# A change to a kernel

A Trainium2 kernel in raw Bass. Each change is traced through the code before it is run; then its result is given, and at the end why.

## The inputs

From the reference program:

~~~python
kernel_name = 'mk_vit_tower_postln_d1_tok_img1024_r4_32d1c8'
~~~

The reference program's inputs, by name, type and shape:

~~~text
x: float32 [16, 3, 96, 96]
L0_tok_ln1_w: float32 [768]
L0_tok_W: float32 [256, 768]
L0_tok_ln2_w: float32 [256]
L0_attn_Wq: float32 [2048, 256]
L0_attn_Wk: float32 [2048, 256]
L0_attn_Wv: float32 [2048, 256]
L0_attn_Wo: float32 [256, 2048]
L0_attn_lambda_q1: float32 [8, 128]
L0_attn_lambda_k1: float32 [8, 128]
L0_attn_lambda_q2: float32 [8, 128]
L0_attn_lambda_k2: float32 [8, 128]
L0_attn_rms_scale: float32 [256]
L0_ffn_Wg: float32 [256, 8]
L0_ffn_W1: float32 [8, 256, 352]
L0_ffn_W2: float32 [8, 256, 352]
L0_ffn_W3: float32 [8, 352, 256]
L0_ffn_Ws1: float32 [256, 704]
L0_ffn_Ws2: float32 [256, 704]
L0_ffn_Ws3: float32 [704, 256]
~~~

## The kernel

This version passes the check below. Parts that the changes do not touch are left out, as marked.

~~~python
from contextlib import ExitStack
import concourse.bass as bass
from concourse import mybir
F32 = mybir.dt.float32
F32R = mybir.dt.float32r
U32 = mybir.dt.uint32
BF16 = mybir.dt.bfloat16
ACT = mybir.ActivationFunctionType
ALU = mybir.AluOpType
AX_X = mybir.AxisListType.X
P = 128
IMAGES = 16
IMG_TOK = 36
TOK = IMAGES * IMG_TOK
TILES = 5
TROWS = [min(P, TOK - P * t) for t in range(TILES)]
D = 256
DC = D // P
# ... lines 19 to 21 left out
HALF = TOK // 2
GRP = 3 * IMG_TOK
F_BANK = (6, 7, 6, 7, 6)
GRPS = -(-HALF // GRP)
GROWS = [min(GRP, HALF - GRP * g) for g in range(GRPS)]
# ... lines 27 to 37 left out
STEPS = 2 * CHUNKS
EARLY = STEPS - 2
XW = D + 2
# ... lines 41 to 50 left out
def build(nc, x, tokw, consts, pe_tab, g2, wqk, wv, wo, ident_d, masks, wg, tri_d, route_d, s12, s3, w12, w3, wexp, out):
    ctx = ExitStack()
    with ctx:
        def sb(name, shape, dt=F32, home=ctx):
            return home.enter_context(nc.sbuf_tensor(name, shape, dt))
        def sem(name):
            return ctx.enter_context(nc.semaphore(name))
# ... lines 58 to 70 left out
        hx = sb("hx", [P, TILES, XW])
        h = hx[:, :, 1:1 + D]
# ... lines 73 to 87 left out
        both = sb("both", [P, TILES, EXPERTS], BF16)
        rconst = sb("rconst", [P, OVER * EXPERTS + EXPERTS * (EXPERTS + 1) + MORE * (EXPERTS - 1)])
        limits = rconst[:, 0:OVER * EXPERTS].rearrange("p (e j) -> p e j", j=OVER)
        before = rconst[:, OVER * EXPERTS:OVER * EXPERTS + EXPERTS * (EXPERTS + 1)].rearrange("p (e f) -> p e f", f=EXPERTS + 1)
# ... lines 92 to 95 left out
        pos = sb("pos", [P, 2 * TILES], U32)
# ... lines 97 to 103 left out
        with ExitStack() as first:
# ... lines 105 to 111 left out
            zero = sb("zero", [P, XW], home=first)
# ... lines 113 to 115 left out
        with ExitStack() as second:
            hT = [sb(f"hT{i}", [P, DC, TOK], F32R, home=second) for i in range(2)]
            qkT = sb("qkT", [P, 4, HALF], home=second)
# ... lines 119 to 131 left out
            aT = sb("aT", [GRP, HALF], home=second)
            axT = [sb(f"axT{i}", [P, DC, HALF], F32R, home=second) for i in range(2)]
            oT = [sb(f"oT{i}", [P, 2, DC, TOK], F32R, home=second) for i in range(2)]
            sq = sb("sq", [P, DC, HALF], home=second)
            sqs = sb("sqs", [P, 2, TOK], home=second)
        h2T = [sb(f"h2T{i}", [P, DC, TOK], F32R) for i in range(2)]
        sil = sb("sil", [P, 2, HALF])
        hraw = sb("hraw", [P, 2, HALF])
        hh = [sb(f"hh{i}", [P, 2, HALF], F32R) for i in range(2)]
        yT = sb("yT", [P, DC, TOK])
        xrow = sb("xrow", [P, X_RING, XW])
# ... lines 143 to 156 left out
        ps = ctx.enter_context(nc.psum_tensor("ps", [P, 8, 512], F32))
        h_dram = nc.dram_tensor("h_scratch", (TOK, D), F32, kind="Internal").ap()
        xs_dram = nc.dram_tensor("slot_scratch", (SLOTS, XW), F32, kind="Internal").ap()
        xs_flat = xs_dram.rearrange("s d -> (s d)").unsqueeze(1)
# ... lines 161 to 231 left out
        h2_ready = sem("h2_ready")
# ... lines 233 to 238 left out
        diff_ready = sem("diff_ready")
        index_ready = sem("index_ready")
        exp_ready = sem("exp_ready")
        weight_part = sem("weight_part")
        hi_12 = sem("hi_12")
        lo_12 = sem("lo_12")
        lo_12b = sem("lo_12b")
        hi_3 = sem("hi_3")
        lo_3 = sem("lo_3")
        pe_up = sem("pe_up")
        act_sil = sem("act_sil")
        dve_h = sem("dve_h")
        act_h = sem("act_h")
        dve_hl = sem("dve_hl")
        pe_dn = sem("pe_dn")
        y_first = sem("y_first")
        y_second = sem("y_second")
        pe_yt = sem("pe_yt")
        y_tok = sem("y_tok")
        stat4 = sem("stat4")
        y_done = sem("y_done")
        iota_ready = sem("iota_ready")
        picked = sem("picked")
        pe_rank = sem("pe_rank")
        placing = sem("placing")
        nearing = sem("nearing")
        pos_ready = sem("pos_ready")
# ... lines 266 to 271 stand in the diff
        we_hi = sem("we_hi")
        we_lo = sem("we_lo")
        pe_eu = sem("pe_eu")
        e_sil = sem("e_sil")
        e_hid = sem("e_hid")
        pe_eh = sem("pe_eh")
        e_hT = sem("e_hT")
        pe_ey = sem("pe_ey")
        y_row = sem("y_row")
        slot_ready = sem("slot_ready")
        diag_ready = sem("diag_ready")
        pe_rows = sem("pe_rows")
        pe_sum = sem("pe_sum")
        ld_we = sem("ld_we")
        ld_xr = [sem(f"ld_xr{i}") for i in range(X_RING)]
        ys_stored = [sem(f"ys_stored{i}") for i in range(3)]
        ld_y = [sem(f"ld_y{t}") for t in range(TILES)]
        ld_x = [sem(f"ld_x{t}") for t in range(TILES)]
        ld_qk = [sem(f"ld_qk{i}") for i in range(2)]
        ld_v = sem("ld_v")
        ld_o = sem("ld_o")
        ld_12 = [sem(f"ld_12_{i}") for i in range(2)]
        ld_3 = [sem(f"ld_3_{i}") for i in range(2)]
        block = ctx.enter_context(nc.Block())
        def tcols(t):
            return slice(P * t, P * t + TROWS[t])
        def part(at, n):
            return slice(at, at + n) if isinstance(at, int) else bass.ds(at, n)
# ... lines 300 to 302 left out
        def _(sp):
            for t in range(TILES):
                sp.dma_start(xr[0:TROWS[t], t, :], x[P * t:P * t + TROWS[t], :]).then_inc(ld_x[t], 16)
# ... lines 306 to 320 left out
            for t in range(TILES):
                sp.wait_ge(h_ready, t + 1)
                sp.dma_start(h_dram[P * t:P * t + TROWS[t], :], h[0:TROWS[t], t, :]).then_inc(h_stored, 16)
# ... lines 324 to 332 left out
            sp.wait_ge(mem_ready, 1)
            sp.dma_start(xs_dram.rearrange("(r p) d -> p r d", p=P),
                         zero[:, :].unsqueeze(1).broadcast_to([P, SLOT_TILES, XW])).then_inc(xs_zero, 16)
            def load_expert(e):
                sp.dma_start(we[:, EW * e:EW * e + EW], wexp[e, :, :]).then_inc(ld_we, 16)
            for hd in range(1, HEADS):
                if hd + 1 < HEADS:
                    sp.wait_ge(lo_qk, hd)
                    sp.dma_start(qk_raw[:, (hd + 1) % 2, :], wqk[hd + 1, :, :]).then_inc(ld_qk[(hd + 1) % 2], 16)
                sp.wait_ge(lo_v, hd)
                sp.dma_start(v_raw[:], wv[hd, :, :]).then_inc(ld_v, 16)
                sp.wait_ge(lo_o, hd)
                sp.dma_start(o_raw[:], wo[hd, :, :]).then_inc(ld_o, 16)
                if hd == 1:
                    sp.wait_ge(wg_split, 2)
                    sp.wait_ge(pe_z, TILES)
                    sp.wait_ge(xs_zero, 16)
                load_expert(hd - 1)
            load_expert(EXPERTS - 1)
            for c in range(2, CHUNKS):
                sp.wait_ge(*((lo_12, c - 1) if c < 4 else (lo_12b, c - 3)))
                sp.dma_start(r12[:, c % 2, :, :, :], w12[c - 1, :, :]).then_inc(ld_12[c % 2], 16)
                sp.wait_ge(lo_3, c - 1)
# ... lines 356 to 362 stand in the diff
                sp.wait_ge(pe_x, j + 1)
                sp.wait_ge(slot_ready, j + 1)
                load_rows(j + X_RING)
            for r in range(3):
                sp.wait_ge(ys_stored[r], 16 * len(range(r, SLOT_TILES, 3)))
            choices = ys_dram[0:2 * TOK, :].rearrange("(i n) d -> n i d", i=2)
            for t in range(TILES):
                sp.dma_start(ygot[0:TROWS[t], :, t, :], choices[P * t:P * t + TROWS[t], :, :]).then_inc(ld_y[t], 16)
            for t in range(TILES):
                sp.wait_ge(y_done, t + 1)
                sp.dma_start(out[P * t:P * t + TROWS[t], :], h[0:TROWS[t], t, :]).then_inc(out_stored, 16)
            sp.wait_ge(out_stored, 16 * TILES)
        def mm3(o, lhs, rhs, first, last):
            nc.tensor.matmul(o, lhs[0], rhs[0], start=first, stop=False)
            nc.tensor.matmul(o, lhs[0], rhs[1], start=False, stop=False)
            return nc.tensor.matmul(o, lhs[1], rhs[0], start=False, stop=last)
        @block.tensor
        def _(pe):
            def keep_busy(n, bank):
                for _ in range(n):
                    nc.tensor.matmul(ps[:, bank, 0:P], ones[:, :], ones[:, :], start=True, stop=True)
            pe.wait_ge(mem_ready, 1)
            keep_busy(16, 7)
            pe.wait_ge(ld_ident, 16)
            def patch_transposes(t):
                n = TROWS[t]
# ... lines 389 to 396 left out
            def token_product(t):
                n = TROWS[t]
# ... lines 399 to 407 left out
            def h_transposes(t):
                n = TROWS[t]
# ... lines 410 to 435 left out
            def project(u, it, j):
                hd, hs, bank = u // 2, (u // 2) % 2, j
# ... lines 438 to 447 left out
                cols = slice(HALF * (u % 2), HALF * (u % 2) + HALF)
                for k in range(DC):
                    l = mm3(ps[:, bank, 0:HALF], [a[:, hs, c0 + k * D:c0 + k * D + P] for a in qks],
# ... lines 451 to 491 left out
            def values(u, it):
# ... lines 493 to 495 left out
                for e in range(DC):
# ... lines 497 to 500 left out
                    for k in range(DC):
                        if e == 0:
                            pe.wait_ge(dve_ax, 2 * u + k + 1 + 8 * it)
                        l = mm3(ps[:, 2 + e, 0:HALF], [a[:, hs, k * D + P * e:k * D + P * e + P] for a in vs],
                                [a[:, k, :] for a in axT], k == 0, k == DC - 1)
                    l.then_inc(pe_o, 1)
            def sum_squares(hd, t, bank):
                return nc.tensor.matmul(ps[0:TROWS[t], bank, t:t + 1], sqs[:, hd % 2, tcols(t)], ones[:, 0:1],
# ... lines 509 to 516 left out
            def output_tile(hd, t, bank):
                for k in range(DC):
                    l = mm3(ps[0:TROWS[t], bank, 0:D], [a[:, hd % 2, k, tcols(t)] for a in oT],
                            [a[:, hd % 2, k * D:k * D + D] for a in os_], k == 0, k == DC - 1)
                l.then_inc(pe_f, 1)
            def output_tiles(hd, it, tiles):
                for t in tiles:
# ... lines 524 to 528 left out
                    elif t == 1:
# ... lines 530 to 591 left out
            def h2_transposes(t):
                n = TROWS[t]
                pe.wait_ge(h2_ready, t + 1)
# ... lines 595 to 617 left out
            def up(v, it=0, halves=(0, 1)):
                c, cs, m = v // 2, (v // 2) % 2, up_rows(v // 2)
                cols = slice(HALF * (v % 2), HALF * (v % 2) + HALF)
# ... lines 621 to 624 left out
                if v >= 2 and v not in (EARLY, EARLY + 1):
                    pe.wait_ge(act_sil, v - 1 + 4 * it)
                for i in halves:
                    if v == EARLY:
                        pe.wait_ge(e_sil, SLOT_TILES - 1 + i)
                    elif v == EARLY + 1:
                        pe.wait_ge(e_hid, SLOT_TILES - 1 + i)
                    elif v >= 2 and i == 1:
                        pe.wait_ge(dve_h, v - 1 + 4 * it)
                    for k in range(DC):
                        l = mm3(ps[0:m, 2 * (v % 2) + i, 0:HALF], [a[:, cs, i, k, 0:m] for a in w12s],
                                [a[:, k, cols] for a in h2T], k == 0, k == DC - 1)
                    l.then_inc(pe_up, 1)
            def down(v, it=0):
# ... lines 639 to 642 left out
                for k in range(DC):
                    l = mm3(ps[:, 4 + 2 * (v % 2) + k, 0:HALF], [a[0:m, cs, P * k:P * k + P] for a in w3s],
                            [a[0:m, v % 2, :] for a in hh], c == 0, v >= EARLY - 2)
                l.then_inc(pe_dn, 1)
            def route(t):
# ... lines 648 to 651 left out
                for k in (0, 1):
                    hi = (ps[0:TROWS[t], 7, o:o + 2 * EXPERTS], h2T[0][:, k, tcols(t)], wgs[:, k, :])
                    lo = (ps[0:TROWS[t], 7, o:o + EXPERTS], h2T[1][:, k, tcols(t)], wgs[:, k, 0:EXPERTS])
# ... lines 655 to 657 left out
            def ranks():
                pe.wait_ge(picked, 2)
                for t in range(TILES + 1):
                    o = ps[:, 7, P + EXPERTS * t:P + EXPERTS * t + EXPERTS]
                    for q in range(min(t + 1, TILES)):
                        n = TROWS[q]
                        l = nc.tensor.matmul(o, (trib if q == t else onesb)[0:n, :], both[0:n, q, :],
                                             start=q == 0, stop=q == min(t, TILES - 1))
                l.then_inc(pe_rank, 1)
            up(0, 0, (0,))
            route(0)
            h2_transposes(4)
            for t in range(1, TILES):
                route(t)
            up(0, 0, (1,))
            up(1)
            ranks()
            up(2)
            down(0)
            up(3)
            pe.wait_ge(pos_ready, 1)
            down(1)
            for v in range(4, EARLY):
# ... lines 681 to 691 stand in the diff
                for k in range(DC):
                    l = nc.tensor.transpose(ps[:, bank, P * k:P * k + P], xrow[:, j % X_RING, 1 + P * k:1 + P * k + P],
                                            ident[:, :])
                l.then_inc(pe_x, 1)
            def expert_of(j):
                if j < EXPERTS:
                    return j
                return pe.value_load(owner[0:1, j - EXPERTS:j - EXPERTS + 1], min_val=0, max_val=EXPERTS - 1)
            def expert_up(j, i):
                if i == 0:
                    pe.wait_ge(x_col, j + 1)
                    pe.wait_ge(we_lo, 2 * (j + 1))
                    if j >= 2:
                        pe.wait_ge(e_sil, j - 1)
                else:
                    if j == 0:
                        pe.wait_ge(act_sil, EARLY)
                    elif j == 1:
                        pe.wait_ge(y_tok, TILES)
                    else:
                        pe.wait_ge(e_hid, j - 1)
                for k in range(DC):
                    c = (2 * i + k) * HID
# ... lines 715 to 718 left out
                pe.wait_ge(e_hid, j + 1)
                if j == 0:
                    pe.wait_ge(y_tok, 1)
                else:
                    pe.wait_ge(e_hT, j)
                for c in range(HCH):
                    m = min(P, HID - P * c)
                    l = nc.tensor.transpose(ps[0:m, 4, P * c:P * c + P], ehid[:, j % 2, P * c:P * c + m], ident[:, :])
                l.then_inc(pe_eh, 1)
            def expert_down(j, e):
                pe.wait_ge(e_hT, j + 1)
                if j == 0:
                    pe.wait_ge(y_tok, 3)
                else:
                    pe.wait_ge(y_row, j)
                for c in range(HCH):
                    m = min(P, HID - P * c)
                    l = nc.tensor.matmul(ps[:, 6, 0:D], ehT[0:m, j % 2, c, :],
                                         we[0:m, part(e * EW + UPW + c * D, D)], start=c == 0, stop=c == HCH - 1)
                l.then_inc(pe_ey, 1)
            def shared_rows(t):
                n = TROWS[t]
                if t == 0:
# ... lines 742 to 748 stand in the diff
            down(EARLY - 2)
# ... lines 750 to 760 stand in the diff
            for j in range(1, SLOT_TILES):
                e = e_next
                expert_up(j, 0)
                hidden_transposes(j - 1)
                expert_up(j, 1)
                if j + 1 < SLOT_TILES:
                    x_transposes(j + 1)
                    if j + 1 == EXPERTS:
                        pe.wait_ge(owner_ready, 1)
                    e_next = expert_of(j + 1)
                expert_down(j - 1, e_last)
                e_last = e
            hidden_rows = [a[:, :, :].rearrange("p a n -> p (a n)") for a in hh]
            def rows_down(c, t):
                n = TROWS[t]
                if t == 0:
                    pe.wait_ge(lo_3, c + 1)
                pe.wait_ge(dve_hl, 2 * c + (1 if t < 2 else 2))
                l = mm3(ps[0:n, ROW_BANK[t], 0:D], [a[:, tcols(t)] for a in hidden_rows], [a[:, c % 2, :] for a in w3s],
                        False, False)
                l.then_inc(pe_rows, 1)
            def row_bank_free(t):
                if t == 0:
                    pe.wait_ge(x_col, SLOT_TILES)
                elif t == 1:
                    pe.wait_ge(y_tok, TILES)
                elif t == 2:
                    pe.wait_ge(e_hT, SLOT_TILES)
                elif t == 3:
                    pe.wait_ge(y_row, SLOT_TILES)
                else:
                    pe.wait_ge(*((act_sil, STEPS - 1) if EARLY < STEPS else (e_sil, SLOT_TILES)))
            def residual(t):
                n = TROWS[t]
                row_bank_free(t)
                nc.tensor.matmul(ps[0:n, ROW_BANK[t], 0:D], ident[0:n, 0:n], h[0:n, t, :], start=True, stop=False)
            def add_results(t):
                n = TROWS[t]
# ... lines 799 to 806 left out
            up(EARLY, 0, (0,))
            hidden_transposes(SLOT_TILES - 1)
            up(EARLY, 0, (1,))
            expert_down(SLOT_TILES - 1, e_last)
            up(EARLY + 1)
# ... lines 812 to 823 left out
        def _(act):
            def copy(o, i, scale=1.0):
                return nc.scalar.activation(o, i, ACT.Copy, scale=scale)
            def patch_apply(t):
                n = TROWS[t]
# ... lines 829 to 831 left out
            def patches_hi(t):
                n = TROWS[t]
                for b in range(2):
                    act.wait_ge(pe_t, 2 * t + b + 1)
                    copy(xT[0][:, 3 * b:3 * b + 3, tcols(t)],
                         ps[:, 2 * (t % 2) + b, 0:384].rearrange("p (k n) -> p k n", k=3)[:, :, 0:n]).then_inc(act_t, 1)
            def h_hi(t):
                n = TROWS[t]
                act.wait_ge(pe_ht, t + 1)
                copy(hT[0][:, :, tcols(t)],
# ... lines 842 to 844 left out
            for k in range(KC):
                copy(tws[0][:, k, :], tw[:, k, :], gam1[:, k:k + 1]).then_inc(tw_hi, 1)
# ... lines 847 to 852 left out
            copy(qks[0][:, 0, :], qk_raw[:, 0, :]).then_inc(hi_qk, 1)
# ... lines 854 to 862 left out
            def proj_copy(u, it, j):
                act.wait_ge(pe_q, 4 * u + j + 1 + 16 * it)
                copy(qkT[:, j, :], ps[:, j, 0:HALF]).then_inc(act_q, 1)
            def attn_hi(u, it):
                act.wait_ge(pe_pt, u + 1 + 4 * it)
                copy(aT[:], ps[0:GRP, 6, 0:HALF]).then_inc(act_pt, 1)
# ... lines 869 to 871 left out
            def ax_hi(u, it):
                for k in range(DC):
                    act.wait_ge(pe_ax, 2 * u + k + 1 + 8 * it)
                    copy(axT[0][:, k, :], ps[:, k, 0:HALF]).then_inc(act_ax, 1)
            def o_hi(u, it, e):
                act.wait_ge(pe_o, 2 * u + e + 1 + 8 * it)
                copy(oT[0][:, (u // 2) % 2, e, HALF * (u % 2):HALF * (u % 2) + HALF], ps[:, 2 + e, 0:HALF],
# ... lines 879 to 881 left out
                nc.scalar.activation(sq[:, e, :], ps[:, 2 + e, 0:HALF], ACT.Square).then_inc(act_o, 1)
            def step(s, it=0):
# ... lines 884 to 892 left out
                if s % 2 == 0 and s < UNITS:
# ... lines 894 to 897 left out
                    copy(vs[0][:, hd % 2, :], v_raw[:]).then_inc(hi_v, 1)
                if 1 <= s <= UNITS:
                    ax_hi(s - 1, it)
                if s % 2 == 1 and (s + 3) // 2 < HEADS:
# ... lines 902 to 905 left out
                    copy(qks[0][:, hd % 2, :], qk_raw[:, hd % 2, :]).then_inc(hi_qk, 1)
# ... lines 907 to 909 left out
                if s % 2 == 0 and s < UNITS:
# ... lines 911 to 913 left out
                    copy(os_[0][:, hd % 2, :], o_raw[:]).then_inc(hi_o, 1)
# ... lines 915 to 919 left out
            copy(qks[0][:, 1, :], qk_raw[:, 1, :]).then_inc(hi_qk, 1)
# ... lines 921 to 937 left out
            def h2_hi(t):
                n = TROWS[t]
                act.wait_ge(pe_h2t, t + 1)
                copy(h2T[0][:, :, tcols(t)],
# ... lines 942 to 944 left out
            def silu(v, it=0):
                m = up_rows(v // 2)
                act.wait_ge(pe_up, 2 * v + 1 + 8 * it)
                if v >= 2:
                    act.wait_ge(dve_h, v - 1 + 4 * it)
                nc.scalar.activation(sil[0:m, v % 2, :], ps[0:m, 2 * (v % 2), 0:HALF], ACT.Silu).then_inc(act_sil, 1)
            def hidden_hi(v, it=0):
                m = up_rows(v // 2)
                act.wait_ge(dve_h, v + 1 + 4 * it)
                if v >= EARLY + 2:
                    act.wait_ge(pe_rows, 3 if v == EARLY + 2 else TILES)
                elif v >= 2:
                    act.wait_ge(pe_dn, v - 1 + 4 * it)
                copy(hh[0][0:m, v % 2, :], hraw[0:m, v % 2, :]).then_inc(act_h, 1)
            def act_expert(j):
                if j < EXPERTS:
                    return j
                if j == EXPERTS:
                    act.wait_ge(owner_ready, 1)
                return act.value_load(owner[0:1, j - EXPERTS:j - EXPERTS + 1], min_val=0, max_val=EXPERTS - 1)
            def weights_hi(j, e):
                if j == 0:
                    act.wait_ge(ld_we, 16 * EXPERTS)
                if j >= W_RING:
                    act.wait_ge(pe_eu, 2 * (j - W_RING + 1))
                copy(weu[0][:, j % W_RING, :], we[:, part(e * EW, UPW)]).then_inc(we_hi, 1)
            def split12_hi(c):
                act.wait_ge(pe_up, 4 * (c - 1))
                act.wait_ge(ld_12[c % 2], 16 * (c // 2 + 1))
                copy(w12s[0][:, c % 2, :, :, :], r12[:, c % 2, :, :, :]).then_inc(hi_12, 1)
            def split3_hi(c):
                act.wait_ge(pe_dn, 2 * (c - 1))
                act.wait_ge(ld_3[c % 2], 16 * (c // 2 + 1))
                copy(w3s[0][:, c % 2, :], r3[:, c % 2, :]).then_inc(hi_3, 1)
            def columns_hi(j):
                act.wait_ge(pe_x, j + 1)
# ... lines 981 to 990 stand in the diff
                if v + 1 < EARLY:
                    silu(v + 1)
                hidden_hi(v)
                if v == EARLY - 1:
                    columns_hi(0)
                if v == 1:
                    act.wait_ge(ld_3[1], 16)
                    copy(w3s[0][:, 1, :], r3[:, 1, :]).then_inc(hi_3, 1)
                elif v % 2 == 1 and v < EARLY - 1:
                    split3_hi(v // 2 + 1)
# ... lines 1001 to 1009 stand in the diff
                    act.wait_ge(e_hid, j - 1)
                nc.scalar.activation(esil[:, j % 2, :], ps[:, j % 2, 0:HID], ACT.Silu).then_inc(e_sil, 1)
            def hidden_columns(j):
                act.wait_ge(pe_eh, j + 1)
                if j >= 2:
                    act.wait_ge(pe_ey, j - 1)
                m = HID - 2 * P
                copy(ehT[:, j % 2, 0:2, :], ps[:, 4, 0:2 * P].rearrange("p (c n) -> p c n", c=2))
                copy(ehT[0:m, j % 2, 2, :], ps[0:m, 4, 2 * P:3 * P]).then_inc(e_hT, 1)
            def gate(t):
                if t == 0:
                    act.wait_ge(weight_part, 3)
                copy(diag[:, 0, t, :], ident[:, :], prb[:, t, 2:3])
                copy(diag[:, 1, t, :], ident[:, :], prb[:, t, 3:4]).then_inc(diag_ready, 1)
            for j in range(SLOT_TILES):
                expert_silu(j)
                if j >= 1:
                    hidden_columns(j - 1)
                if 1 <= j < SLOT_TILES - 1:
                    columns_hi(j + 1)
                if j + W_RING < SLOT_TILES:
                    weights_hi(j + W_RING, e_hi)
                if j + W_RING + 1 < SLOT_TILES:
# ... lines 1033 to 1037 left out
            silu(EARLY)
            hidden_columns(SLOT_TILES - 1)
            hidden_hi(EARLY)
            for v in range(EARLY + 1, STEPS):
                silu(v)
                if v > EARLY + 1:
# ... lines 1044 to 1046 left out
        def _(dve):
# ... lines 1048 to 1054 left out
            for c in (0, XW - 1):
# ... lines 1056 to 1069 left out
            def patch_norm(t):
                n = TROWS[t]
# ... lines 1072 to 1077 left out
            def patches_lo(t):
                n = TROWS[t]
# ... lines 1080 to 1085 left out
            def token_stats(t):
                n = TROWS[t]
# ... lines 1088 to 1092 left out
            def token_norm(t):
                n = TROWS[t]
# ... lines 1095 to 1101 left out
                V.scalar_tensor_tensor(h[0:n, t, :], h[0:n, t, :], rstd[0:n, t:t + 1], pet[0:n, t, :],
                                       ALU.mult, ALU.add).then_inc(h_ready, 1)
            def h_lo(t):
                n = TROWS[t]
# ... lines 1106 to 1122 left out
            V.tensor_scalar(nlam[:], nlam[:], -LAMBDA_INIT, None, ALU.add).then_inc(lam_ready, 1)
# ... lines 1124 to 1138 left out
            def row_max(u, it):
# ... lines 1140 to 1144 left out
                for j in range(2):
                    l = V.tensor_tensor(m_view[:, j, :, :], s_view[:, j, :, :],
                                        mask[:].unsqueeze(1).broadcast_to([GRP, GRPS, GRP]), ALU.add)
# ... lines 1148 to 1156 left out
            def row_sum(u, it):
                dve.wait_ge(act_exp, u + 1 + 4 * it)
                V.tensor_reduce(ssum[:], prob[:], AX_X, ALU.add).then_inc(dve_sum, 1)
# ... lines 1160 to 1162 left out
            def lambda_scale(u, it):
                dve.wait_ge(dve_rec, u + 1 + 4 * it)
                lam = nlam[0:GRP, u // 2:u // 2 + 1] if isinstance(it, int) else nlam[0:GRP, bass.ds(u // 2 + 2 * it, 1)]
                V.tensor_scalar(rsum[:, GRPS:2 * GRPS], rsum[:, GRPS:2 * GRPS], lam, None, ALU.mult).then_inc(dve_r, 1)
            def weigh_first():
# ... lines 1168 to 1171 left out
                V.tensor_tensor(attn[:], prob[:, 0:GRPS, :], prob[:, GRPS:2 * GRPS, :], ALU.add).then_inc(attn_ready, 1)
            def add_tile(t, bank):
                n = TROWS[t]
                V.scalar_tensor_tensor(h[0:n, t, :], ps[0:n, bank, 0:D], rinv[0:n, t:t + 1], h[0:n, t, :],
                                       ALU.mult, ALU.add).then_inc(dve_f, 1)
# ... lines 1177 to 1184 left out
            def mean_squares(rows, cols, bank):
                c = 1.0 / (OUT_C * OUT_C)
                return V.tensor_scalar(ms[0:rows, cols], ps[0:rows, bank, cols], c / D, EPS * c, ALU.mult, ALU.add)
            def ax_lo(u, it):
                for k in range(DC):
                    dve.wait_ge(act_ax, 2 * u + k + 1 + 8 * it)
                    V.tensor_tensor(axT[1][:, k, :], ps[:, k, 0:HALF], axT[0][:, k, :].bitcast(F32),
                                    ALU.subtract).then_inc(dve_ax, 1)
            def o_lo(u, it, halves=(0, 1)):
                cols = slice(HALF * (u % 2), HALF * (u % 2) + HALF)
                for e in halves:
                    dve.wait_ge(act_o, 2 * u + e + 1 + 8 * it)
                    V.scalar_tensor_tensor(oT[1][:, (u // 2) % 2, e, cols], ps[:, 2 + e, 0:HALF], rms[:, e:e + 1],
# ... lines 1198 to 1250 left out
            def split3_hi(c, it=0):
                m = up_rows(c)
                if c >= 2:
                    dve.wait_ge(pe_dn, 2 * (c - 1) + 4 * it)
# ... lines 1255 to 1261 left out
            def row_stats(t):
                n = TROWS[t]
                V.bn_stats(bns[0:n, t, 0, :], h[0:n, t, :]).then_inc(stat3, 1)
            def row_mean(t):
                n = TROWS[t]
                dve.wait_ge(stat3, 2 * t + 1)
                V.bn_aggr(mv[0:n, t, :], bns[0:n, t, 0, :]).then_inc(stat3, 1)
            def normalise(t):
                n = TROWS[t]
                dve.wait_ge(rstd3, t + 1)
                V.tensor_scalar(h[0:n, t, :], h[0:n, t, :], mv[0:n, t, 0:1], rstd[0:n, t:t + 1],
                                ALU.subtract, ALU.mult).then_inc(h2_ready, 1)
            def h2_lo(t):
                n = TROWS[t]
# ... lines 1276 to 1344 left out
            def route_top():
# ... lines 1346 to 1350 left out
                V.tensor_tensor(logit[:, 0:4, :], parts[:, 0:4, 0:EXPERTS], logit[:, 0:4, :], ALU.add)
                V.tensor_tensor(logit[0:64, 4, :], parts[0:64, 4, 0:EXPERTS], logit[0:64, 4, :],
                                ALU.add).then_inc(logit_ready, 1)
# ... lines 1354 to 1364 left out
            def route_picks():
                dve.wait_ge(iota_ready, 1)
# ... lines 1367 to 1373 left out
                V.tensor_tensor(both[:], pick[:, 0, :, :], pick[:, 1, :, :], ALU.add).then_inc(picked, 1)
            def route_places():
# ... lines 1376 to 1378 left out
                near, near_at, far, far_at = (rank[:, q, :, :] for q in range(4))
                shape = [P, 2, TILES, EXPERTS]
                V.tensor_tensor(over[:], counts.unsqueeze(2).broadcast_to([P, EXPERTS, OVER]), limits, ALU.is_gt).then_inc(placing, 1)
                for i in range(2):
                    l = V.tensor_tensor(place[:, i, :, :], pick[:, i, :, :], ranks, ALU.mult)
                l.then_inc(nearing, 1)
                dve.wait_ge(placing, 1)
                V.tensor_reduce(ntile[:, 0:EXPERTS], over[:], AX_X, ALU.add).then_inc(placing, 1)
                dve.wait_ge(nearing, 1)
                V.tensor_reduce(near, place[:], AX_X, ALU.add).then_inc(nearing, 1)
                dve.wait_ge(placing, 2)
                V.tensor_tensor(ahead[:], ntile[:, :].unsqueeze(1).broadcast_to([P, EXPERTS, EXPERTS + 1]), before, ALU.mult).then_inc(placing, 1)
                dve.wait_ge(nearing, 2)
                V.scalar_tensor_tensor(near_at, topf[:, :, :].rearrange("p t i -> p i t"), float(P), near, ALU.mult, ALU.add).then_inc(nearing, 1)
                dve.wait_ge(placing, 3)
                V.tensor_reduce(base[:], ahead[:], AX_X, ALU.add).then_inc(placing, 1)
                dve.wait_ge(nearing, 3)
                for i in range(2):
                    l = V.tensor_scalar(near_at[:, i, :], near_at[:, i, :], float(XW), float(i), ALU.mult, ALU.add)
                l.then_inc(nearing, 1)
                dve.wait_ge(placing, 4)
                step_of = base[:, :].unsqueeze(1).broadcast_to([P, TILES, EXPERTS])
                for i in range(2):
                    l = V.tensor_tensor(place[:, i, :, :], pick[:, i, :, :], step_of, ALU.mult)
                l.then_inc(placing, 1)
                dve.wait_ge(placing, 5)
                V.tensor_reduce(far, place[:], AX_X, ALU.add).then_inc(placing, 1)
                dve.wait_ge(placing, 6)
# ... lines 1407 to 1418 stand in the diff
                V.tensor_scalar(prb[:, :, 2:3], prb[:, :, 1:2], 1.0, None, ALU.add).then_inc(weight_part, 1)
                dve.wait_ge(weight_part, 1)
                V.reciprocal(prb[:, :, 2:3], prb[:, :, 2:3]).then_inc(weight_part, 1)
                dve.wait_ge(weight_part, 2)
                V.tensor_tensor(prb[:, :, 3:4], prb[:, :, 1:2], prb[:, :, 2:3], ALU.mult).then_inc(weight_part, 1)
            def hidden(v, it=0):
                m = up_rows(v // 2)
                dve.wait_ge(act_sil, v + 1 + 4 * it)
                dve.wait_ge(pe_up, 2 * v + 2 + 8 * it)
                if v >= 2:
                    dve.wait_ge(act_h, v - 1 + 4 * it)
                    dve.wait_ge(dve_hl, v - 1 + 4 * it)
                V.tensor_tensor(hraw[0:m, v % 2, :], ps[0:m, 2 * (v % 2) + 1, 0:HALF], sil[0:m, v % 2, :],
                                ALU.mult).then_inc(dve_h, 1)
            def hidden_lo(v, it=0):
                m = up_rows(v // 2)
                dve.wait_ge(act_h, v + 1 + 4 * it)
                V.tensor_tensor(hh[1][0:m, v % 2, :], hraw[0:m, v % 2, :], hh[0][0:m, v % 2, :].bitcast(F32),
                                ALU.subtract).then_inc(dve_hl, 1)
            def split12_lo(c):
                dve.wait_ge(hi_12, c + 1)
                V.tensor_tensor(w12s[1][:, c % 2, :, :, :], r12[:, c % 2, :, :, :], w12s[0][:, c % 2, :, :, :].bitcast(F32),
                                ALU.subtract).then_inc(lo_12b, 1)
            def ffn_step(v):
                hidden(v)
                if v % 2 == 1 and v < EARLY - 1:
                    split12_lo(v // 2 + 2)
                hidden_lo(v)
                if v % 2 == 1 and v < EARLY - 1:
                    split3_lo(v // 2 + 1)
            def weights_lo(j, e, half):
                dve.wait_ge(we_hi, j + 1)
                if half == 0 and j >= W_RING:
                    dve.wait_ge(pe_eu, 2 * (j - W_RING + 1))
                n = UPW // 2
                V.tensor_tensor(weu[1][:, j % W_RING, n * half:n * half + n], we[:, part(e * EW + n * half, n)],
                                weu[0][:, j % W_RING, n * half:n * half + n].bitcast(F32), ALU.subtract).then_inc(we_lo, 1)
            weights_lo(0, 0, 0)
            route_top()
            route_picks()
            ffn_step(0)
            route_places()
            ffn_step(1)
            route_weights()
            weights_lo(0, 0, 1)
            for v in range(2, EARLY):
                ffn_step(v)
                if v in (2, 4, 6):
                    weights_lo(1 + (v - 2) // 4, 1 + (v - 2) // 4, (v - 2) // 2 % 2)
            e_lo = W_RING
            def dve_expert(j):
                if j < EXPERTS:
                    return j
                if j == EXPERTS:
# ... lines 1473 to 1479 stand in the diff
                r = j % X_RING
# ... lines 1481 to 1489 stand in the diff
                dve.wait_ge(e_sil, j + 1)
                dve.wait_ge(pe_eu, 2 * j + 2)
                if j >= 2:
                    dve.wait_ge(pe_eh, j - 1)
                V.tensor_tensor(ehid[:, j % 2, :], ps[:, 2 + j % 2, 0:HID], esil[:, j % 2, :], ALU.mult).then_inc(e_hid, 1)
            def result_rows(j):
                dve.wait_ge(pe_ey, j + 1)
                if j >= 3:
                    dve.wait_ge(ys_stored[j % 3], 16 * (j // 3))
                V.tensor_copy(yrow[:, j % 3, :], ps[:, 6, 0:D]).then_inc(y_row, 1)
            def y_add(t):
                n = TROWS[t]
                dve.wait_ge(pe_yt, t + 1)
                V.tensor_tensor(h[0:n, t, :], ps[0:n, Y_BANK[t], 0:D], h[0:n, t, :], ALU.add).then_inc(y_tok, 1)
            def sum_stats(t):
                n = TROWS[t]
                dve.wait_ge(pe_sum, t + 1)
                V.bn_stats(bns[0:n, t, 0, :], ps[0:n, ROW_BANK[t], 0:D]).then_inc(stat4, 1)
                dve.wait_ge(stat4, 2 * t + 1)
                V.bn_aggr(mv[0:n, t, :], bns[0:n, t, 0, :]).then_inc(stat4, 1)
            def sum_norm(t):
                n = TROWS[t]
# ... lines 1512 to 1526 stand in the diff
                    result_rows(j - 1)
                if j + W_RING < SLOT_TILES:
                    for half in range(2):
                        weights_lo(j + W_RING, e_lo, half)
                if j + W_RING + 1 < SLOT_TILES:
                    e_lo = dve_expert(j + W_RING + 1)
                if j == 6:
                    split3_lo(CHUNKS - 1)
            hidden(EARLY)
            result_rows(SLOT_TILES - 1)
            hidden_lo(EARLY)
            for v in range(EARLY + 1, STEPS):
                hidden(v)
                hidden_lo(v)
            for t in range(TILES):
                sum_stats(t)
                if t >= 1:
                    sum_norm(t - 1)
            sum_norm(TILES - 1)
        @block.gpsimd
        def _(pool):
            G = nc.gpsimd
            steps = [0]
            def lo(o, i, hi, done):
                return G.tensor_tensor(o, i, hi.bitcast(F32), ALU.subtract).then_inc(done, 1)
            def inv_std(t, done, start, ready):
                pool.wait_ge(done, start + 2 * t + 2)
                n = TROWS[t]
                G.tensor_scalar(mv[0:n, t, 1:2], mv[0:n, t, 1:2], EPS, 1.0, ALU.add, ALU.mult).then_inc(eps_added, 1)
                steps[0] += 1
                pool.wait_ge(eps_added, steps[0])
                G.tensor_tensor(rstd[0:n, t:t + 1], mv[0:n, t, 1:2], mhalf[0:n, 0:1], ALU.pow).then_inc(ready, 1)
            G.iota(spare[:], pattern=[[P, SLOT_TILES]], base=2 * TOK, channel_multiplier=1,
                   allow_small_or_imprecise_dtypes=True)
            G.iota(iota[:], pattern=[[1, EXPERTS]], base=0, channel_multiplier=0,
                   allow_small_or_imprecise_dtypes=True).then_inc(iota_ready, 1)
            for i in range(2):
                G.iota(hx[:, :, (XW - 1) * i], pattern=[[P, TILES]], base=TOK * i, channel_multiplier=1,
                       allow_small_or_imprecise_dtypes=True).then_inc(iota_ready, 1)
            def neg_mean_over_std(t):
                n = TROWS[t]
                inv_std(t, stat1, 0, rstd1)
                G.tensor_scalar(nmr[0:n, t:t + 1], mv[0:n, t, 0:1], -1.0, 1.0, ALU.mult, ALU.mult).then_inc(neg_mean, 1)
                pool.wait_ge(neg_mean, t + 1)
                pool.wait_ge(rstd1, t + 1)
                G.tensor_tensor(nmr[0:n, t:t + 1], nmr[0:n, t:t + 1], rstd[0:n, t:t + 1], ALU.mult).then_inc(nmr_ready, 1)
# ... lines 1573 to 1578 left out
            G.tensor_tensor(qks[1][:, 0, 0:2 * D], qk_raw[:, 0, 0:2 * D], qks[0][:, 0, 0:2 * D].bitcast(F32), ALU.subtract)
# ... lines 1580 to 1583 left out
            def weigh(u, it):
                pool.wait_ge(dve_r, u + 1 + 4 * it)
                G.tensor_tensor(prob[:], prob[:], rsum[:, :].unsqueeze(2).broadcast_to([GRP, 2 * GRPS, GRP]),
# ... lines 1587 to 1589 left out
                G.tensor_tensor(attn[:], prob[:, 0:GRPS, :], prob[:, GRPS:2 * GRPS, :], ALU.add).then_inc(attn_ready, 1)
            def add_squares(u, it):
                pool.wait_ge(act_o, 2 * u + 2 + 8 * it)
                G.tensor_tensor(sqs[:, (u // 2) % 2, HALF * (u % 2):HALF * (u % 2) + HALF], sq[:, 0, :], sq[:, 1, :],
                                ALU.add).then_inc(pool_sq, 1)
            def step(s, it=0):
# ... lines 1596 to 1605 left out
                if s % 2 == 1 and s >= 3:
# ... lines 1607 to 1610 left out
                    G.tensor_tensor(rinv[:], ms[:], mhalf[:], ALU.pow).then_inc(pool_rinv, 1)
# ... lines 1612 to 1626 left out
            step(13)
            split12_lo(0)
            step(14)
            pool.wait_ge(hi_v, HEADS)
            lo(vs[1][:, 1, :], v_raw[:], vs[0][:, 1, :], lo_v)
            pool.wait_ge(dve_stat, 7)
            pool.wait_ge(dve_f, 30)
            G.tensor_tensor(rinv[:], ms[:], mhalf[:], ALU.pow).then_inc(pool_rinv, 1)
            weigh(15, 0)
            pool.wait_ge(hi_o, HEADS)
            lo(os_[1][:, 1, :], o_raw[:], os_[0][:, 1, :], lo_o)
            add_squares(14, 0)
            pool.wait_ge(dve_stat, 8)
            pool.wait_ge(dve_f, 32)
            G.tensor_tensor(rinv[:, 0:2], ms[:, 0:2], mhalf[:, 0:2], ALU.pow).then_inc(pool_rinv, 1)
            split12_lo(1)
            inv_std(0, stat3, 0, rstd3)
            inv_std(1, stat3, 0, rstd3)
            add_squares(15, 0)
            pool.wait_ge(dve_stat, 9)
            pool.wait_ge(dve_f, 35)
            G.tensor_tensor(rinv[:, 2:5], ms[:, 2:5], mhalf[:, 2:5], ALU.pow).then_inc(pool_rinv, 1)
            for t in range(2, TILES):
# ... lines 1650 to 1663 stand in the diff
                G.indirect_dma_start(ys_dram, bass.IndirectOffsetOnAxis(slot[:, j:j + 1], 0), yrow[:, j % 3, :], None,
                                     bounds_check=2 * TOK + SLOTS - 1).then_inc(ys_stored[j % 3], 16)
            for t in range(TILES):
                inv_std(t, stat4, 0, rstd4)
def kernel(**inputs):
    import numpy as np
    import concourse.bacc as bacc
    from concourse.bass_utils import run_bass_kernel_spmd as run
    f = {k: np.asarray(v) for k, v in inputs.items()}
    c = np.ascontiguousarray
    a = {}
    a["x"] = c(f["x"].reshape(16, 3, 6, 16, 6, 16).transpose(0, 2, 4, 1, 3, 5).reshape(TOK, PATCH))
    a["tokw"] = c(f["L0_tok_W"].T.reshape(KC, P, D).transpose(1, 0, 2))
    a["consts"] = c(np.concatenate([
        f["L0_tok_ln1_w"].reshape(KC, P).T, f["L0_attn_rms_scale"].reshape(2, P).T,
        f["L0_attn_lambda_q1"].T, f["L0_attn_lambda_k1"].T, f["L0_attn_lambda_q2"].T, f["L0_attn_lambda_k2"].T], axis=1))
    omega = np.arange(D // 4, dtype=np.float32) / np.float32(D // 4 - 1)
    omega = (np.float32(1.0) / np.float32(10000.0) ** omega).astype(np.float32)
    yy, xx = np.meshgrid(np.arange(6, dtype=np.float32), np.arange(6, dtype=np.float32), indexing="ij")
    yo, xo = yy.reshape(-1)[:, None] * omega[None, :], xx.reshape(-1)[:, None] * omega[None, :]
    a["pe_tab"] = c(np.tile(np.concatenate([np.sin(xo), np.cos(xo), np.sin(yo), np.cos(yo)], axis=1), (IMAGES, 1)).astype(np.float32))
    a["g2"] = c(f["L0_tok_ln2_w"].reshape(1, D))
    def head_in(w):
# ... lines 1687 to 1700 left out
    a["route"] = c(np.concatenate([
        np.tile(P * (1 + np.arange(OVER)), EXPERTS), XW * steps.reshape(-1), XW * firsts.reshape(-1)]).astype(np.float32).reshape(1, -1))
# ... lines 1703 to 1722 left out
~~~

## The check

Each version is built for the chip and then run in the instruction-level simulator with its race detector on. The run must end, and the outputs must be finite and agree with the reference within bounds. A version can fail by a data race, a semaphore race, a deadlock, NaN or inf, wrong values, a read of memory that it has not written, or a refusal by the build. The simulator fills memory that was never written with NaN and refuses most reads of bytes that still belong to an earlier tile. The race detector takes semaphore waits and drains, with what follows from them, as order. Queue order serves between TensorE's matmuls and transposes, except in the row-tile case below; on another engine it does not order a compute instruction's write after an earlier compute instruction's read, whatever the distance. It also counts as data races, when nothing orders them, two engines on one PSUM bank and 32-partition quadrant, reads included; two matmuls from different row tiles of one tiling mode into one bank and quadrant; and two Pool instructions in which different Q7 cores both read or both write the same 16 partitions, the cores being counted from each operand's start partition. A wait on an engine's compute instruction covers its earlier compute instructions. Most reads of SBUF or PSUM bytes last written under another tensor's name are refused, padding included.

## Change 1, to the kernel above

~~~diff
--- before.py
+++ after.py
@@ -266,6 +266,7 @@
         owner_ready = sem("owner_ready")
         xs_zero = sem("xs_zero")
         scattered = sem("scattered")
+        last_pair = sem("last_pair")
         pe_x = sem("pe_x")
         x_hi = sem("x_hi")
         x_col = sem("x_col")
@@ -356,7 +357,7 @@
                 sp.dma_start(r3[:, c % 2, :], w3[c - 1, :, :]).then_inc(ld_3[c % 2], 16)
             def load_rows(j):
                 sp.dma_start(xrow[:, j % X_RING, :], xs_dram[P * j:P * j + P, :]).then_inc(ld_xr[j % X_RING], 16)
-            sp.wait_ge(scattered, 16 * 2 * TILES)
+            sp.wait_ge(scattered, 16 * (2 * TILES - 1))
             for j in range(X_RING):
                 load_rows(j)
             for j in range(SLOT_TILES - X_RING):
@@ -681,11 +682,13 @@
                 up(v)
                 down(v - 2)
             def x_transposes(j):
-                bank = 1 if j == 0 else 5
+                bank = (1, 3, 5)[min(j, 2)]
                 pe.wait_ge(ld_xr[j % X_RING], 16 * (j // X_RING + 1))
                 if j == 0:
                     pe.wait_ge(dve_h, EARLY - 1)
                 elif j == 1:
+                    pe.wait_ge(dve_h, EARLY)
+                elif j == 2:
                     pe.wait_ge(y_tok, 2)
                 else:
                     pe.wait_ge(x_col, j)
@@ -742,7 +745,8 @@
                     pe.wait_ge(y_first, 2)
                 elif t == 2:
                     pe.wait_ge(y_second, 2)
-                    pe.wait_ge(dve_h, EARLY)
+                elif t == 4:
+                    pe.wait_ge(x_col, 2)
                 for k in range(DC):
                     l = nc.tensor.transpose(ps[0:n, Y_BANK[t], P * k:P * k + P], yT[:, k, tcols(t)], ident[:, :])
                 l.then_inc(pe_yt, 1)
@@ -750,11 +754,11 @@
             pe.wait_ge(ld_we, 16 * EXPERTS)
             x_transposes(0)
             down(EARLY - 1)
+            x_transposes(1)
             expert_up(0, 0)
             shared_rows(0)
             shared_rows(1)
             expert_up(0, 1)
-            x_transposes(1)
             for t in range(2, TILES):
                 shared_rows(t)
             e_last, e_next = 0, expert_of(1)
@@ -981,10 +985,12 @@
                 if j >= 2:
                     act.wait_ge(pe_eu, 2 * (j - 1))
                 copy(xcol[0][:, j % 2, :, :],
-                     ps[:, 1 if j == 0 else 5, 0:D].rearrange("p (k n) -> p k n", k=DC)).then_inc(x_hi, 1)
+                     ps[:, (1, 3, 5)[min(j, 2)], 0:D].rearrange("p (k n) -> p k n", k=DC)).then_inc(x_hi, 1)
             weights_hi(0, 0)
             h2_hi(4)
             silu(0)
+            act.wait_ge(iota_ready, 3)
+            copy(hx[64:P, TILES - 1, 0:1 + D], hx[0:64, TILES - 1, 1:XW]).then_inc(last_pair, 1)
             for v in range(EARLY):
                 if v % 2 == 1 and v < EARLY - 1:
                     split12_hi(v // 2 + 2)
@@ -1001,9 +1007,12 @@
                 if v in (0, 2):
                     weights_hi(v // 2 + 1, v // 2 + 1)
             e_hi = W_RING
+            act.wait_ge(pe_dn, EARLY - 1)
+            for k in range(DC):
+                copy(yT[:, k, 0:HALF], ps[:, 4 + k, 0:HALF]).then_inc(y_first, 1)
+            columns_hi(1)
             act.wait_ge(pe_dn, EARLY)
             copy(yT[:, 0, HALF:TOK], ps[:, 6, 0:HALF]).then_inc(y_second, 1)
-            columns_hi(1)
             def expert_silu(j):
                 act.wait_ge(pe_eu, 2 * j + 1)
                 if j >= 2:
@@ -1407,12 +1416,14 @@
                 V.scalar_tensor_tensor(far_at, near, float(P), far, ALU.is_ge, ALU.mult).then_inc(placing, 1)
                 dve.wait_ge(placing, 7)
                 dve.wait_ge(nearing, 4)
-                V.tensor_tensor(pos[:, :].rearrange("p (i t) -> p i t", i=2), near_at, far_at, ALU.add).then_inc(pos_ready, 1)
+                V.tensor_tensor(pos[:, :].rearrange("p (i t) -> p i t", i=2), near_at, far_at, ALU.add).then_inc(placing, 1)
+                dve.wait_ge(placing, 8)
+                V.tensor_copy(pos[64:P, TILES - 1:TILES], pos[0:64, 2 * TILES - 1:2 * TILES]).then_inc(pos_ready, 1)
                 V.tensor_tensor(past[:], base[0:1, 1:EXPERTS].unsqueeze(1).broadcast_to([1, MORE, EXPERTS - 1]),
                                 firsts[0:1, :, :], ALU.is_le).then_inc(placing, 1)
-                dve.wait_ge(placing, 8)
+                dve.wait_ge(placing, 9)
                 V.tensor_reduce(turn[:], past[:], AX_X, ALU.add).then_inc(placing, 1)
-                dve.wait_ge(placing, 9)
+                dve.wait_ge(placing, 10)
                 V.tensor_copy(owner[:], turn[:]).then_inc(owner_ready, 1)
             def route_weights():
                 dve.wait_ge(exp_ready, 1)
@@ -1473,7 +1484,7 @@
                     dve.wait_ge(owner_ready, 1)
                 return dve.value_load(owner[0:1, j - EXPERTS:j - EXPERTS + 1], min_val=0, max_val=EXPERTS - 1)
             def columns(j):
-                bank = 1 if j == 0 else 5
+                bank = (1, 3, 5)[min(j, 2)]
                 dve.wait_ge(x_hi, j + 1)
                 V.tensor_tensor(xcol[1][:, j % 2, :, :], ps[:, bank, 0:D].rearrange("p (k n) -> p k n", k=DC),
                                 xcol[0][:, j % 2, :, :].bitcast(F32), ALU.subtract).then_inc(x_col, 1)
@@ -1481,9 +1492,6 @@
                 V.scalar_tensor_tensor(slot[:, j:j + 1], xrow[:, r, 0:1], xrow[:, r, XW - 1:XW], spare[:, j:j + 1],
                                        ALU.min, ALU.min).then_inc(slot_ready, 1)
             columns(0)
-            dve.wait_ge(pe_dn, EARLY - 1)
-            for k in range(DC):
-                V.tensor_copy(yT[:, k, 0:HALF], ps[:, 4 + k, 0:HALF]).then_inc(y_first, 1)
             dve.wait_ge(pe_dn, EARLY)
             V.tensor_copy(yT[:, 1, HALF:TOK], ps[:, 7, 0:HALF]).then_inc(y_second, 1)
             def expert_hidden(j):
@@ -1512,15 +1520,17 @@
                 dve.wait_ge(rstd4, t + 1)
                 V.tensor_scalar(h[0:n, t, :], ps[0:n, ROW_BANK[t], 0:D], mv[0:n, t, 0:1], rstd[0:n, t:t + 1],
                                 ALU.subtract, ALU.mult).then_inc(y_done, 1)
-            dve.wait_ge(scattered, 16 * 2 * TILES)
+            columns(1)
+            dve.wait_ge(scattered, 16 * (2 * TILES - 1))
             y_add(0)
             y_add(1)
-            columns(1)
+            expert_hidden(0)
             for t in range(2, TILES):
                 y_add(t)
             weights_lo(2, 2, 1)
             for j in range(SLOT_TILES):
-                expert_hidden(j)
+                if j >= 1:
+                    expert_hidden(j)
                 if 1 <= j < SLOT_TILES - 1:
                     columns(j + 1)
                 if j >= 1:
@@ -1650,14 +1660,17 @@
                 inv_std(t, stat3, 0, rstd3)
             pool.wait_ge(diff_ready, 1)
             G.tensor_tensor(prb[:, :, 1:2].rearrange("p t a -> p (t a)"), euler[:], prb[:, :, 0:1].rearrange("p t a -> p (t a)"), ALU.pow).then_inc(exp_ready, 1)
+            pool.wait_ge(h2_ready, TILES)
             pool.wait_ge(xs_zero, 16)
             pool.wait_ge(pos_ready, 1)
-            pool.wait_ge(h2_ready, TILES)
-            for t in range(TILES):
+            for t in range(TILES - 1):
                 for i in range(2):
-                    n, c = TROWS[t], TILES * i + t
-                    G.indirect_dma_start(xs_flat, bass.IndirectOffsetOnAxis(pos[0:n, c:c + 1], 0),
-                                         hx[0:n, t, i:i + 1 + D], None).then_inc(scattered, 16)
+                    c = TILES * i + t
+                    G.indirect_dma_start(xs_flat, bass.IndirectOffsetOnAxis(pos[:, c:c + 1], 0),
+                                         hx[:, t, i:i + 1 + D], None).then_inc(scattered, 16)
+            pool.wait_ge(last_pair, 1)
+            G.indirect_dma_start(xs_flat, bass.IndirectOffsetOnAxis(pos[:, TILES - 1:TILES], 0),
+                                 hx[:, TILES - 1, 0:1 + D], None).then_inc(scattered, 16)
             for j in range(SLOT_TILES):
                 pool.wait_ge(slot_ready, j + 1)
                 pool.wait_ge(y_row, j + 1)
~~~

### Trace

1. Inventory, in diff order.
- New semaphore `last_pair`.
- SP waits for `scattered` 16·(2·5−1) = 144 instead of 160.
- `x_transposes` uses banks 1, 3, 5 for j = 0, 1, ≥2, with waits `dve_h` EARLY for j=1 and `y_tok` 2 for j=2.
- `shared_rows`: the `dve_h` EARLY wait at t=2 goes; `x_col` 2 at t=4 comes.
- PE runs `x_transposes(1)` right after `down(EARLY - 1)`.
- `columns_hi` takes the new banks; ACT gains a copy inside `hx[64:P, 4]`.
- ACT takes the two `y_first` copies and runs `columns_hi(1)` before its `y_second` copy.
- DVE: `pos` now increments `placing` to 8, a copy fills `pos[64:P, 4]`, later waits become 9 and 10.
- DVE `columns` takes the new banks; its `y_first` copies go; `columns(1)` and `expert_hidden(0)` move earlier.
- Pool scatters 8 full-tile DMAs plus one combined DMA for tile 4.

2. Does the combined scatter carry the right data? XW = 258. Column 0 of `hx` holds 128t+p, column 257 holds 576+128t+p, and columns 1 to 256 hold h. An i=0 row is `0:257` placed at slot·258; an i=1 row is `1:258` placed at slot·258+1. The ACT copy puts `hx[0:64, 4, 1:258]` into `hx[64:P, 4, 0:257]`, which is 257 elements on each side. Row 64+p therefore holds h followed by id 576+512+p, exactly the old i=1 row for p. Its index must be old `pos[p, 9]`, and the new copy reads `pos[0:64, 9:10]` and writes `pos[64:P, 4:5]`. That matches. Rows 0 to 63 keep `pos[p, 4]` and `hx[p, 4, 0:257]`, the old i=0 row.

3. Can destinations inside the one DMA collide? The Trainium skill's DMA page warns that duplicate indices in one scatter lose data. A token's two choices have different experts and so different slots. Ranges slot·258+[0,257) and slot'·258+[1,258) for different slots do not meet.

4. Is the ACT copy ordered and legal? Its h source was written by `normalise(4)`, which makes `h2_ready` 5. `h2_transposes(4)` waits for that, and `h2_hi(4)` waits for `pe_h2t` 5 before the copy in ACT order. Its id source and the old column 0 at rows 64 to 127 come from the Pool iotas. These make `iota_ready` 1, 2, 3, and `act.wait_ge(iota_ready, 3)` covers both the read and the overwrite. Start partitions are 0 and 64, in fp32 SBUF. Printed uses of `h` at t=4 stop at row 64, so rows 64 to 127 have no other printed user.

5. Could a later write to h overtake the copy's read or the DMAs' reads? `y_add(4)` writes `h[0:64, 4]`. The chain is copy, `last_pair` 1, Pool's wait, the ninth DMA, `scattered` 144, then DVE's wait before `y_add(0)`. There are 8+1 = 9 DMAs of 16 each, so 144 is the full sum; no partial count is used. SP uses the same total before loading rows.

6. The DVE chain in `route_places`. Increments of `placing`: over 1, ntile 2, ahead 3, base 4, place 5, far 6, far_at 7, pos 8, past 9, turn 10. The copy waits for 8, so it neither reads stale `pos` nor races the overlapping write. `turn` waits 9 and `owner` waits 10, each for its own producer. `pos_ready` is on the copy, and covers the earlier `pos` write. Slot·258 for a few thousand slots stays far below 2^24, where fp32 is exact.

7. Pool's moved waits: `h2_ready`, `xs_zero` and `pos_ready` all still precede the first DMA. For columns 0 and 257, Pool has waited on its later `eps_added` increments, which cover the iotas. `last_pair` arrives after `silu(0)`, which needs only `pe_up` 1, and does not depend on the scatter.

8. Bank 3 for `x_transposes(1)`. EARLY is even, so v=EARLY−1 uses banks 2 and 3. `hidden(EARLY-1)` is the bank 3 reader and makes `dve_h` EARLY, which the transposes await. ACT `columns_hi(1)` waits for `pe_x` 2, and DVE `columns(1)` waits for `x_hi` 2, so the two bank 3 reads are in sequence. For j=0, bank 1 and `dve_h` EARLY−1 are unchanged.

9. Who next writes bank 3? `Y_BANK` is left out. `hidden_transposes` waits for `y_tok` 1 on bank 4, the j=2 transposes wait for `y_tok` 2 on bank 5, and `expert_down(0)` waits for `y_tok` 3 on bank 6. This gives t=0,1,2 as 4, 5, 6. `expert_up(1,1)` on bank 3 waits for `y_tok` TILES, which fits t=4 on bank 3 and t=3 on bank 7. The new `x_col` 2 wait at t=4 then covers both readers. Were t=3 on bank 3, `shared_rows(3)` would race `columns(1)`; the printed lines do not exclude that, though they lean against it. `expert_up(1,0)` also waits for `x_col` 2 before `expert_up(1,1)`.

10. Does dropping `dve_h` EARLY at t=2 lose an order? `x_transposes(1)` waited for it earlier on PE, so it holds for everything after.

11. The moved `y_first` copies. ACT waits for `pe_dn` EARLY−1, meaning `down(EARLY-2)` is complete in banks 4 and 5. PE meanwhile writes 6 and 7 in `down(EARLY-1)`. The two increments make 2, and `shared_rows(0)` waits for `y_first` 2 (that line directly follows `if t == 0:`) before touching bank 4. `y_second` still gets one increment from ACT and one from DVE, and is awaited at 2. The halves of `yT` are disjoint.

12. Deadlock by hand. PE: `x_transposes(0)`, `down(EARLY-1)`, `x_transposes(1)`, `expert_up(0,0)` (`x_col` 1, `we_lo` 2), `shared_rows(0,1)`, `expert_up(0,1)`, `shared_rows(2..4)`. ACT: `columns_hi(0)`, `y_first`, `columns_hi(1)`, `y_second`, `expert_silu(0)`. DVE: `columns(0)`, `y_second`, `columns(1)`, `y_add(0,1)`, `expert_hidden(0)` (`e_sil` 1, `pe_eu` 2), `y_add(2..4)`. `expert_hidden(0)` needs `expert_up(0,1)`, which waits for nothing from later `y_add`s. `shared_rows(4)` needs `x_col` 2, already made by DVE. No cycle appears.

13. Loop counts. `columns(1)` and `columns_hi(1)` run once each, and j=1 in both loops goes to index 2. `expert_hidden(0)` is skipped inside the loop, so `e_hid` still rises once per j. At j=2, `x_transposes(2)` follows `expert_up(1,1)`, so bank 5 is free through `y_tok` 2. For j=3 it waits for `x_col` 3, the previous reader of bank 5. ACT's j=2 copy waits for `pe_eu` 2 before reusing `xcol` half 0. `weights_lo(2,2,1)` still precedes the main loop, and PE needs only `we_lo` 4 for j=1.

14. Weighing. The riskiest new access is bank 3 between `columns(1)` and `shared_rows`, closed by `pe.wait_ge(x_col, 2)` at t=4 if tile 4 owns that bank. The combined scatter is closed by `last_pair`, `placing` 8 and `scattered` 144. No printed line leads to a fault; the forecast is that the version passes, with the hidden `Y_BANK` table as the main reservation.

Verdict before the run: it passes the check (chance of passing: 86 in 100).

### Result

The version passed the check. It also gave the right result on a Trainium2 chip.

## Why change 1 passed

A near version failed with a data race:

~~~text
RaceCondition: Serialization hazard (Pool instruction with Q7 core 4 writing SBUF partitions 64-79 then Pool instruction with Q7 core 0 writing SBUF partitions 64-79): the earlier instruction is Pool instruction #132 and engine Pool is only synchronized with Pool instructions through #131 when the current instruction issues; two Q7 cores both reading, or both writing, the same 16 SBUF partitions at the same time can corrupt data and hang the Pool engine (seen on trn2 hardware). Make the Pool engine wait for the earlier instruction's completion before it issues the current one.
Earlier instruction:
[cut]
~~~

From that version to this one:

~~~diff
--- before.py
+++ after.py
@@ -990,4 +990,6 @@
             h2_hi(4)
             silu(0)
+            act.wait_ge(iota_ready, 3)
+            copy(hx[64:P, TILES - 1, 0:1 + D], hx[0:64, TILES - 1, 1:XW]).then_inc(last_pair, 1)
             for v in range(EARLY):
                 if v % 2 == 1 and v < EARLY - 1:
@@ -1660,6 +1662,4 @@
             G.tensor_tensor(prb[:, :, 1:2].rearrange("p t a -> p (t a)"), euler[:], prb[:, :, 0:1].rearrange("p t a -> p (t a)"), ALU.pow).then_inc(exp_ready, 1)
             pool.wait_ge(h2_ready, TILES)
-            pool.wait_ge(iota_ready, 3)
-            G.tensor_copy(hx[64:P, TILES - 1, 0:1 + D], hx[0:64, TILES - 1, 1:XW]).then_inc(last_pair, 1)
             pool.wait_ge(xs_zero, 16)
             pool.wait_ge(pos_ready, 1)
~~~

The place most likely to break is the copy that builds the second half of the last pair, because it writes from partition 64. The version runs it on ACT: `copy(hx[64:P, TILES - 1, 0:1 + D], hx[0:64, TILES - 1, 1:XW]).then_inc(last_pair, 1)`.

The near version issued the same copy as `G.tensor_copy(...)` on Pool. The deciding rule comes from the message and the check's text: Q7 cores are counted from an operand's start partition. Its output starts at 64, so core 0 writes partitions 64-79. A Pool instruction whose output starts at 0 has core 4 on those partitions. The message does not print instruction #132. It is likely the `ALU.pow` into `prb[:, :, 1:2]`, the last printed Pool compute before the copy. The waits on `h2_ready` and `iota_ready` do not cover it. The GPSIMD page also says consecutive Pool instructions are no barrier between cores.

On ACT this Pool pair does not exist. `act.wait_ge(iota_ready, 3)` orders the copy after Pool's iotas into `hx`, and `pool.wait_ge(last_pair, 1)` holds the ninth scatter until the copy has landed. No run of a version lacking either wait is shown.

The trace in hindsight. Steps 4 and 5 decided it: the ACT copy waits for `iota_ready` 3, `last_pair` holds the ninth DMA, and 9·16 = 144 is the full count. They do not examine how Q7 cores map to a copy starting at 64, the risk that ACT placement avoids. Step 9 inferred the left-out `Y_BANK`, and step 6 took "a few thousand slots" for the unprinted `SLOTS`. The pass settles that the checker finds no race on bank 3; it does not print the table. The chip gave the right result too.

To carry over. When a copy between partition ranges is added, check its engine: on Pool, an output starting at partition 64 puts core 0 where an output starting at 0 has core 4, so an earlier such instruction needs a completion wait between them.
